# A change to a kernel

A Trainium2 kernel in raw Bass. Each change is traced through the code before it is run; then its result is given, and at the end why.

## The inputs

The reference program's inputs, by name, type and shape:

~~~text
x: float32 [4096, 256]
adj: float32 [4096, 4096]
L0_gnn_W: float32 [256, 256]
L0_gnn_b: float32 [256]
L1_gnn_W_sa: float32 [256, 256]
L1_gnn_a_sa: float32 [1, 512]
L1_gnn_W_gcnb: float32 [256, 256]
L1_gnn_b_gcnb: float32 [256]
L1_gnn_Wa: float32 [1, 512]
L1_gnn_ba: float32 [1]
L1_gnn_Wb: float32 [1, 512]
L1_gnn_bb: float32 [1]
~~~

## The kernel

This version passes the check below. Parts that the changes do not touch are left out, as marked.

~~~python
from contextlib import ExitStack
import concourse.bass as bass
from concourse import mybir
ALU = mybir.AluOpType
ACT = mybir.ActivationFunctionType
F32 = mybir.dt.float32
F32R = mybir.dt.float32r
U8 = mybir.dt.uint8
P = 128
CHUNK = 512
TPB = CHUNK // P
PACK = 4
EPS_NORM = 1e-5
EPS_SUM = 1e-5
SLOPE = 0.01
ZERO = 48.0
SLOTS = 6
XS_SLOTS = 2
EM_SLOTS = 4
EH_SLOTS = 4
AF_SLOTS = 4
EPI = [2, 8, 14, 20]
LOGITS, GATES, GATED, TANH, RESIDUAL, NORMED = 5, 6, 7, 8, 9, 11
OWN = 7
AHEAD = 4
ONES = P
SHIFT = 1.0 / 15.0
FOLD = -1.0 / 240.0
TILE0 = 8
AGGR0 = 3
LEAD = 2
XT_SLOTS = 3
TILE1 = 7
GATED_LINKS = 4
def two_layer_graph_kernel(nc, x, adj, W0, b0, Wsa, asa, Wg, bg, Wa, ba, Wb, bb, out):
    N, D = x.shape
    NT = N // P
    NB = N // CHUNK
    NG = NT // PACK
    NQ = NT // 2
    KC = D // P
    QUARTER = N // 4
    SPILL = NB - SLOTS
    ROUND = XS_SLOTS * PACK
    UNITS = 4
    JU = NT // UNITS
    x1_dram = nc.dram_tensor("x1_parts", [N, 2 * D], F32, kind="Internal").ap()
    sl_dram = nc.dram_tensor("s_left", [NT, P], F32, kind="Internal").ap()
    spill_dram = nc.dram_tensor("adj_spill", [SPILL, P, NG * CHUNK], F32, kind="Internal").ap()
    with ExitStack() as ctx:
        place = [(nc.sbuf_base + 31) // 32 * 32]
        def sb(name, shape, dt, at=None):
            size = mybir.dt.size(dt)
            for n in shape[1:]:
                size *= n
            size = (size + 31) // 32 * 32
            if at is None:
                at = place[0]
                place[0] += size
            assert at + size <= nc.sbuf_usable_end, (name, at + size - nc.sbuf_usable_end)
            return nc.alloc_sbuf_tensor_at(name, shape, dt, offset=at), at, at + size
        def keep(name, shape, dt):
            return sb(name, shape, dt)[0]
        def sem(name):
            return ctx.enter_context(nc.semaphore(name))
        adjw, a_adjw, _ = sb("adjw", [P, SLOTS, NG, CHUNK], F32)
        ident = keep("ident", [P, P], F32)
        nsr = keep("nsr", [P, NT], F32)
        qsr = keep("qsr", [P, NT], F32)
        degq = keep("degq", [P, 2, 4], F32)
        degs = keep("degs", [P, 2, 4], F32)
        rdeg = keep("rdeg", [P, 4, 2], F32)
        dots = keep("dots", [P, 4, NT], F32)
        consts = keep("consts", [P, 5], F32)
        gbias = keep("gbias", [P, 2], F32)
        stats = keep("stats", [P, 2, 6], F32)
        mv = keep("mv", [P, 2, 2], F32)
        vare = keep("vare", [P, 2], F32)
        rstd = keep("rstd", [P, 2], F32)
        lg = keep("lg", [P, 2, 2], F32)
        eg = keep("eg", [P, 2, 2], F32)
        gc = keep("gc", [P, 2, 2], F32)
        gr = keep("gr", [P, 2, 2], F32)
        row_sb = keep("row_sb", [P, 4], F32)
        den_sb, shift = row_sb[:, 0:2], row_sb[:, 2:4]
        xones = keep("xones", [P, NT], F32)
        b0B = keep("b0B", [P, D], F32)
        VB = keep("VB", [P, 4, D], F32)
        X, a_X, _ = sb("X", [P, NT, 2 * D], F32R)
        X_in, _, _ = sb("X_in", [P, NT, 2 * D], F32, at=a_X)
        raw, a_raw, _ = sb("raw", [P, 4, QUARTER], F32)
        rowb, a_rowb, _ = sb("rowb", [P, 2, N], U8)
        af0, a_af0, _ = sb("af0", [P, UNITS, JU * P], F32R)
        xT_hi, _, at = sb("xT_hi", [P, XT_SLOTS, 2 * D], F32R, at=a_adjw)
        xT_lo, _, at = sb("xT_lo", [P, XT_SLOTS, 2 * D], F32R, at=at)
        W0_in, _, _ = sb("W0_in", [P, KC, 2 * D], F32, at=at)
        W0s, _, at = sb("W0s", [P, KC, 2 * D], F32R, at=at)
        assert at <= a_adjw + NG * CHUNK * mybir.dt.size(F32)
        xres = keep("xres", [P, 4, D], F32)
        pre = keep("pre", [P, 2, D], F32)
        u = keep("u", [P, D], F32)
        x1p = keep("x1p", [P, 2, 2 * D], F32R)
        unit_size = JU * 2 * D * mybir.dt.size(F32)
        xs, _, at = sb("xs", [P, XS_SLOTS, PACK, 2 * D], F32R, at=a_raw)
        assert at <= a_rowb
        slB0, _, at = sb("slB0", [P, CHUNK], F32, at=a_rowb)
        slT1, _, at = sb("slT1", [NT, P], F32, at=at)
        assert at <= a_af0
        af, _, at = sb("af", [P, AF_SLOTS, CHUNK], F32R, at=a_X)
        em, _, at = sb("em", [P, EM_SLOTS, CHUNK], F32, at=at)
        assert at <= a_X + unit_size
        ehi, _, at = sb("ehi", [P, EH_SLOTS, CHUNK], F32R, at=a_X + unit_size)
        elo, _, at = sb("elo", [P, EH_SLOTS, CHUNK], F32R, at=at)
        assert at <= a_X + 2 * unit_size
        a_slB = a_X + 2 * unit_size
        slB, _, at = sb("slB", [P, NB - 1, CHUNK], F32, at=a_X + 2 * unit_size)
        xe, _, at = sb("xe", [P, 2, 2 * D], F32, at=at)
        w, _, at = sb("w", [P, 2, D], F32, at=at)
        r, _, at = sb("r", [P, 2, D], F32, at=at)
        res, _, at = sb("res", [P, 2, D], F32, at=at)
        esl, _, at = sb("esl", [P, NT], F32, at=at)
        epsrow, _, at = sb("epsrow", [P, NT], F32, at=at)
        gatex, _, at = sb("gatex", [P, NT, 2], F32, at=at)
        assert at <= a_raw
        xe4, _, at = sb("xe4", [P, TPB, 2 * D], F32, at=a_slB)
        ones4, _, at = sb("ones4", [P, P], F32, at=at)
        w4, _, at = sb("w4", [P, TPB, D], F32, at=a_X)
        r4, _, at = sb("r4", [P, TPB, D], F32, at=at)
        lg4, _, at = sb("lg4", [P, TPB, 2], F32, at=at)
        eg4, _, at = sb("eg4", [P, TPB, 2], F32, at=at)
        gc4, _, at = sb("gc4", [P, TPB, 2], F32, at=at)
# ... lines 132 to 139 left out
        DG = D + 2
        def parts(name, n):
            whole, at, _ = sb(name, [P, KC, n], F32)
            return whole, keep(name + "_hi", [P, KC, n], F32R), sb(name + "_lo", [P, KC, n], F32R, at=at)[0]
        otA_hi, otA_lo, otE_hi, otE_lo = (keep(name, [P, KC, CHUNK], F32R)
                                          for name in ("otA_hi", "otA_lo", "otE_hi", "otE_lo"))
        fold, _, _ = sb("fold", [P, KC, P], F32, at=a_af0)
        Wsa_sb, Wsa_hi, Wsa_lo = parts("Wsa_sb", DG)
        Wg_sb, Wg_hi, Wg_lo = parts("Wg_sb", DG)
        bgB = keep("bgB", [P, D], F32)
        late = a_adjw + 3 * NG * CHUNK * mybir.dt.size(F32)
        Wsa_0, _, at = sb("Wsa_0", [P, KC, D], F32, at=late)
# ... lines 152 to 155 left out
        bank = [ctx.enter_context(nc.psum_tensor(f"bank{i}", [P, CHUNK], F32)) for i in range(8)]
        fold_ps = [bank[4][:, 0:D], bank[5][:, 0:D + 2]]
        turned, xT_ps, z_ps, prep_ps = bank[2:4], bank[4:7], bank[0:2], bank[7]
        junk = bank[7][:, :].rearrange("p (a n) -> p a n", a=2)
        accA, accE = bank[2:4], bank[0:2]
        e1x = bank[6:8]
        qE, qA = [bank[4]] * TPB, [bank[5]] * TPB
        qE_last, qA_last = [bank[4], bank[6], bank[0], bank[1]], [bank[5], bank[7], bank[2], bank[3]]
        s_const = sem("s_const")
        s_past = sem("s_past")
# ... lines 166 to 191 left out
        s_pl = sem("s_pl")
        s_c0 = sem("s_c0")
        s_rstd0 = sem("s_rstd0")
        s_in = [sem(f"s_in{i}") for i in range(4)]
        s_x1 = sem("s_x1")
        s_dots = sem("s_dots")
        s_x1out = [sem(f"s_x1out{i}") for i in range(2)]
        s_slt = sem("s_slt")
# ... lines 200 to 217 left out
        s_wd = sem("s_wd")
        s_shift = sem("s_shift")
        s_foldc = sem("s_foldc")
        s_fold = sem("s_fold")
# ... lines 222 to 261 left out
        def on_all(row):
            return row.broadcast_to([P, row.shape[-1]])
        def past(eng):
            eng.sem_inc(s_past, 1)
        def after(eng, semaphore, value):
            if not isinstance(value, int) or value > 0:
                eng.wait_ge(semaphore, value)
        def tile_of(m):
            first = SLOTS * TPB
            if isinstance(m, int) and m < NT - first:
                return first + m
            return m - (NT - first)
        def rows_of(m, t):
            return bass.ds((m - t) * P + t, P, PACK)
        def slot_of(s):
            if isinstance(s, int) and s < SPILL:
                return SLOTS - SPILL + s
            return s - SPILL
        def group_of(s):
            return (s + SLOTS) % NG
        def columns(first, last):
            return slice(first * PACK, last * PACK)
        EARLY = ((0, NG - SPILL - 2), (NG - SPILL, NG))
        LATE = (NG - SPILL - 2, NG - SPILL)
        LATE_STEP = 13
        LATE_TILES = (NG - 2) * PACK
        SL_STEP = 11
        def there(m):
            return not isinstance(m, int) or 0 <= m < NT
        def flat(ap):
            return ap.rearrange("p a n -> p (a n)")
        block = ctx.enter_context(nc.Block())
        @block.sync
        def _(sp):
            def raw_quarter(m, t, q):
                after(sp, s_conv, 4 * m + q - 3)
                past(sp)
                sp.dma_start(raw[:, q, :], adj[rows_of(tile_of(m), t), q * QUARTER:(q + 1) * QUARTER])\
                    .then_inc(s_raw[q], 16)
            def raw_in(m, t):
                for q in range(4):
                    raw_quarter(m, t, q)
            def vectors_in(done, pairs):
                for dst, src in pairs:
                    sp.dma_start(dst, src).then_inc(done, 16)
# ... lines 307 to 326 left out
            def tile_in(m, i):
                nt = tile_of(m)
                after(sp, s_x1, m - 3)
                past(sp)
                sp.dma_start(xres[:, i, :], x[rows_of(nt, i), :]).then_inc(s_in[i], 16)
            def tile_out(m, t):
                nt, i = tile_of(m), t % 2
                sp.wait_ge(s_fix, 2 * m + 2)
                past(sp)
                sp.dma_start(x1_dram[rows_of(nt, t), :], x1p[:, i, :].bitcast(F32)).then_inc(s_x1out[i], 16)
            def spill(k):
                sp.wait_ge(s_word, 2 * TPB * (k + 1))
                sp.dma_start(spill_dram[k], adjw[:, slot_of(k), :, :].rearrange("p a n -> p (a n)"))\
                    .then_inc(s_spill, 16)
            def stream(m, t):
                if there(m):
                    raw_in(m, t)
                if there(m - 5):
                    tile_out(m - 5, (t - 5) % TPB)
                if there(m - 1):
                    tile_in(m - 1, (t - 1) % 4)
                for k in range(SPILL):
                    if isinstance(m, int) and m == TPB * (k + 1) + 2:
                        spill(k)
            def sl_out(half, first, last):
                sp.wait_ge(s_slc, half + 1)
                sp.dma_start(sl_dram[first:last, :], (slT0, slT1)[half][0:last - first, :]).then_inc(s_slout, 16)
# ... lines 354 to 362 left out
            def xs_in(n, s):
                after(sp, s_step, PACK * (n - XS_SLOTS + 1))
                past(sp)
                T, i = group_of(s), s % XS_SLOTS
                sp.dma_start(flat(xs[:, i, :, :]).bitcast(F32), x1_dram[T * PACK * P:(T + 1) * PACK * P, :]
                             .rearrange("(p b) d -> p (b d)", b=PACK)).then_inc(s_xs[i], 16)
            def sl_rows(first, last):
                return on_all(sl_dram[first:last, :].rearrange("t p -> (t p)").rearrange("(o n) -> o n", o=1))
            def xe_in(nt, t):
                after(sp, s_mv, nt - 1)
                past(sp)
                sp.dma_start(xe[:, t % 2, :], x1_dram[rows_of(nt, t), :]).then_inc(s_xe[t % 2], 16)
            def res_out(nt, t):
                sp.wait_ge(s_res, nt + 1)
                past(sp)
                sp.dma_start(out[rows_of(nt, t), :], res[:, t % 2, :]).then_inc(s_out[t % 2], 16)
# ... lines 379 to 412 left out
            def back(k):
                sp.wait_ge(s_af, NT * (k + 1))
                sp.dma_start(adjw[:, k, :, :].rearrange("p a n -> p (a n)"), spill_dram[k]).then_inc(s_back, 16)
            def block_streams(p, k, first=False):
                g0 = p * NG + NG
                for T in range(NG):
                    xs_in(g0 + T, T)
                    if T == 2 and k is not None:
                        back(k)
                    if T == 1 and not first:
                        res_out(p * TPB - 1, TPB - 1)
                    for t in range(TPB):
                        if T == (t if t < 2 else (EPI[t - 2] + RESIDUAL) // PACK + 1):
                            xe_in(p * TPB + t, t)
                        if t < TPB - 1 and T == min((EPI[t] + NORMED) // PACK + 1, NG - 1):
                            res_out(p * TPB + t, t)
            for p in range(SPILL):
                block_streams(p, p, p == 0)
            with sp.Fori(SPILL, NB - 1) as p:
                block_streams(p, None)
            last = (NB - 1) * TPB
            res_out(last - 1, TPB - 1)
# ... lines 435 to 447 left out
        def _(pool):
# ... lines 449 to 455 left out
            def degrees(m, t):
                i, d = t % 2, degs[:, t % 2, :]
                def link(ins, k):
                    ins.then_inc(s_rdeg, 1)
                    pool.wait_ge(s_rdeg, 5 * m + k)
                pool.wait_ge(s_conv, 4 * m + 4)
                after(pool, s_pl, 2 * (m - 3))
                link(pool.tensor_tensor(d[:, 0:2], degq[:, i, 0:2], degq[:, i, 2:4], ALU.add), 1)
                link(pool.tensor_tensor(d[:, 2:3], d[:, 0:1], d[:, 1:2], ALU.add), 2)
# ... lines 465 to 468 left out
            def norm_scale(i, seen, value, done, count):
                pool.wait_ge(seen, value)
                pool.tensor_tensor(vare[:, i:i + 1], mv[:, i, 1:2], consts[:, 2:3], ALU.add).then_inc(done, 1)
                pool.wait_ge(done, 2 * count + 1)
                pool.tensor_tensor(rstd[:, i:i + 1], vare[:, i:i + 1], consts[:, 0:1], ALU.pow).then_inc(done, 1)
            def own_z(m, t):
                i = t % 2
                if isinstance(m, int) and m == 0:
                    pool.wait_ge(s_lo, NQ)
                    pool.wait_ge(s_vb, 16 * 5)
                after(pool, s_pl, 2 * (m - 1))
                z = X[:, bass.ds(tile_of(m), 1), :].rearrange("p a n -> p (a n)").bitcast(F32)
                past(pool)
                pool.tensor_tensor(pre[:, i, :], z[:, 0:D], z[:, D:2 * D], ALU.add).then_inc(s_self, 1)
                pool.wait_ge(s_self, 2 * m + 1)
                pool.wait_ge(s_rdeg, 5 * m + 5)
                past(pool)
                pool.tensor_scalar(pre[:, i, :], pre[:, i, :], rdeg[:, t, 1:2], 0.0, ALU.mult, ALU.add)\
                    .then_inc(s_self, 1)
                pool.wait_ge(s_self, 2 * m + 2)
                pool.tensor_tensor(pre[:, i, :], pre[:, i, :], b0B[:, :], ALU.add).then_inc(s_pre, 1)
            def fix(m, i):
                hi, lo = x1p[:, i, ONES:ONES + 1], x1p[:, i, D + ONES:D + ONES + 1]
                pool.wait_ge(s_x1, m + 1)
                past(pool)
                pool.tensor_tensor(xones[:, bass.ds(tile_of(m), 1)], hi.bitcast(F32), lo.bitcast(F32), ALU.add)\
                    .then_inc(s_fix, 1)
                pool.wait_ge(s_fix, 2 * m + 1)
                pool.tensor_tensor(x1p[:, i, :].rearrange("p (a n) -> p a n", n=D)[:, :, ONES],
                                   consts[:, 3:5], consts[:, 3:5], ALU.mult).then_inc(s_fix, 1)
            def tile(m, t):
                if there(m):
                    degrees(m, t)
                if there(m - 2):
                    norm_scale(t % 2, s_c0, TILE0 * (m - 2) + AGGR0, s_rstd0, m - 2)
                if there(m):
                    own_z(m, t)
                if there(m - 2):
                    fix(m - 2, t % 2)
            for m in range((SPILL + 1) * TPB):
                tile(m, m % TPB)
            with pool.Fori(SPILL + 1, NB) as s:
                for t in range(TPB):
                    tile(s * TPB + t, t)
            tile(NT, 0)
            def low(n, k):
                pool.wait_ge(s_ehi, n + 1)
                after(pool, s_step, n - EH_SLOTS + 1)
                pool.tensor_tensor(elo[:, k % EH_SLOTS, :], em[:, k % EM_SLOTS, :],
                                   ehi[:, k % EH_SLOTS, :].bitcast(F32), ALU.subtract).then_inc(s_elo, 1)
            def own_rows(p, nt, t):
                i = t % 2
                pool.wait_ge(s_xe[i], 32 * p + 16 * (t // 2) + 16)
                pool.tensor_tensor(xe[:, i, ONES:ONES + 1], xones[:, bass.ds(nt, 1)],
                                   xe[:, i, D + ONES:D + ONES + 1], ALU.add).then_inc(s_xf, 1)
            for k in range(NT):
                low(k, k)
                if k == 5:
                    norm_scale(1, s_c0, TILE0 * (NT - 1) + AGGR0, s_rstd0, NT - 1)
                if k == 9:
                    fix(NT - 1, 1)
                if k == 20:
                    pool.wait_ge(s_x1out[0], 16 * NT // 2)
                    pool.wait_ge(s_x1out[1], 16 * NT // 2)
                    pool.memset(fold[:, :, :], FOLD).then_inc(s_foldc, 1)
                    pool.wait_ge(s_foldc, 1)
                    pool.memset(fold[0:1, 1, :], 1.0 / 16.0).then_inc(s_foldc, 1)
                if k == 29:
                    pool.wait_ge(s_wsum, 2 * KC)
                    pool.memset(Wsa_sb[0:1, 1, 0:D], 0.0).then_inc(s_wd, 1)
                    pool.memset(Wg_sb[0:1, 1, :], 0.0).then_inc(s_wd, 1)
                    pool.memset(Wsa_sb[:, 0, D:DG], 0.0).then_inc(s_wd, 1)
                    pool.memset(Wsa_sb[:, 1, D + 1:DG], 0.0).then_inc(s_wd, 1)
                    pool.tensor_copy(Wsa_sb[:, 1, D:D + 1], ident[:, 0:1]).then_inc(s_wd, 1)
            with pool.Fori(0, NB - 1) as p:
                for k in range(NT):
                    low(p * NT + NT + k, k)
                    for t in range(TPB):
                        if k == EPI[t] + OWN:
                            own_rows(p, p * TPB + t, t)
                        if k == EPI[t] + RESIDUAL:
                            norm_scale(t % 2, s_mv, p * TPB + t + 1, s_rstd1, p * TPB + t)
            last = (NB - 1) * TPB
            pool.memset(ones4[:, :], 1.0).then_inc(s_one4, 1)
            pool.wait_ge(s_xe4, 16 * TPB)
            pool.tensor_tensor(xe4[:, :, ONES], xones[:, last:last + TPB], xe4[:, :, D + ONES], ALU.add)\
                .then_inc(s_xl4, 1)
            for t in range(TPB):
                pool.wait_ge(s_xl4, 1 + t)
                pool.tensor_scalar(xe4[:, t, D:2 * D], xe4[:, t, D:2 * D], 0.5, None, ALU.add).then_inc(s_xl4, 1)
                pool.wait_ge(s_xl4, 2 + t)
                pool.tensor_tensor(xe4[:, t, 0:D], xe4[:, t, 0:D], xe4[:, t, D:2 * D], ALU.add).then_inc(s_x4, 1)
            for t in range(TPB):
                pool.wait_ge(s_mv4, t + 1)
                pool.tensor_tensor(vr4[:, t:t + 1], mv4[:, t, 1:2], consts[:, 2:3], ALU.add).then_inc(s_vr4, 1)
                if t < TPB - 1:
                    pool.tensor_tensor(nm4[:, t, 0:1], mv4[:, t, 0:1], consts[:, 1:2], ALU.mult).then_inc(s_nv4, 1)
                pool.wait_ge(s_vr4, t + 1)
                pool.tensor_tensor(rs4[:, t:t + 1], vr4[:, t:t + 1], consts[:, 0:1], ALU.pow).then_inc(s_rs4, 1)
                if t < TPB - 1:
                    pool.wait_ge(s_nv4, t + 1)
                    pool.wait_ge(s_rs4, t + 1)
                    pool.tensor_tensor(nm4[:, t, 1:2], nm4[:, t, 0:1], rs4[:, t:t + 1], ALU.mult).then_inc(s_nm4, 1)
        @block.scalar
        def _(act):
            def to_bytes(m, t, q):
                act.wait_ge(s_raw[q], 16 * m + 16)
                if q == 0:
                    after(act, s_turn, 2 * m - 2)
                    after(act, s_rdeg, 5 * m - 5)
                past(act)
                act.activation(rowb[:, t % 2, q * QUARTER:(q + 1) * QUARTER], raw[:, q, :], ACT.Copy,
                               bias=ZERO, accum_out=degq[:, t % 2, q:q + 1]).then_inc(s_conv, 1)
            def copy_words(m, slot, t, h):
                act.wait_ge(s_turn, 2 * m + h + 1)
                act.copy(adjw[:, bass.ds(slot, 1), h * NG // 2:(h + 1) * NG // 2, t * P:(t + 1) * P]
                         .rearrange("p a g i -> p (a g) i"),
                         turned[h][:, :].rearrange("p (g i) -> p g i", i=P)).then_inc(s_word, 1)
            def x_high(q):
                act.wait_ge(s_xt, q + 1)
                after(act, s_z, q - XT_SLOTS + 1)
                act.copy(xT_hi[:, q % XT_SLOTS, :], xT_ps[q % XT_SLOTS][:, :]).then_inc(s_xth, 1)
            def z_high(q):
                act.wait_ge(s_z, q + 1)
                act.copy(X[:, 2 * q:2 * q + 2, 0:D], z_ps[q % 2][:, :].rearrange("p (a n) -> p a n", a=2))\
                    .then_inc(s_hi, 1)
            def tile(m, t, prev):
                if there(m):
                    to_bytes(m, t, 0)
                    to_bytes(m, t, 1)
                copy_words(m - 1, prev, (t - 1) % TPB, 0)
                if there(m):
                    to_bytes(m, t, 2)
                    to_bytes(m, t, 3)
                copy_words(m - 1, prev, (t - 1) % TPB, 1)
# ... lines 604 to 625 left out
            def sl_copy(half, n, turned_sl):
                act.wait_ge(s_slt, half + 1)
                act.copy((slT0, slT1)[half][0:n, :], turned_sl[0:n, 0:P]).then_inc(s_slc, 1)
            def chunk_tiles(s):
                for t in range(TPB):
                    tile(s * TPB + t, t, slot_of(s - 1 if t == 0 else s))
            act.wait_ge(s_spill, 16 * SPILL)
            chunk_tiles(SPILL + 1)
            for t in range(TPB):
                tile((SPILL + 2) * TPB + t, t, slot_of(SPILL + (1 if t == 0 else 2)))
                if t == 1:
                    sl_copy(0, TPB, bank[6])
            with act.Fori(SPILL + 3, NB - 1) as s:
                chunk_tiles(s)
# ... lines 640 to 642 left out
            def tables(first, last):
                act.activation(qsr[:, columns(first, last)], dots[:, 1, columns(first, last)], ACT.Exp, scale=-SLOPE)\
                    .then_inc(s_tabe, 1)
            def step(n, sl, slot, k, first=False):
                T, b = group_of(k // PACK), k % PACK
                after(act, s_afu, n - AF_SLOTS + 1)
                chunk = adjw[:, bass.ds(slot, 1), T:T + 1, :].bitcast(U8)\
                    .rearrange("p a g (i b) -> p (a g i) b", b=PACK)[:, :, b]
                act.activation(af[:, k % AF_SLOTS, :], chunk, ACT.Copy, bias=-ZERO).then_inc(s_af, 1)
                after(act, s_em, n if first else n - 1)
                if not isinstance(n, int):
                    past(act)
                act.activation(e1x[0 if first else k % 2][:, :], sl, ACT.Exp,
                               bias=nsr[:, T * PACK + b:T * PACK + b + 1], scale=SLOPE - 1.0).then_inc(s_e1, 1)
                if not isinstance(n, int) or n > 0:
                    high(n, k)
            def high(n, k):
                act.wait_ge(s_em, n)
                after(act, s_step, n - EH_SLOTS)
                act.copy(ehi[:, (k - 1) % EH_SLOTS, :], em[:, (k - 1) % EM_SLOTS, :]).then_inc(s_ehi, 1)
            act.wait_ge(s_dots, LATE_TILES)
            for first, last in EARLY:
                tables(first, last)
# ... lines 666 to 668 left out
            for k in range(NT):
                step(k, slB0[:, :], 0, k, True)
                if k == SL_STEP + 4:
                    sl_copy(1, NT - TPB, bank[7])
                if k == LATE_STEP:
                    act.wait_ge(s_dots, NT)
                    tables(*LATE)
                    act.activation(esl[:, :], dots[:, 0, :], ACT.Exp, scale=SLOPE).then_inc(s_tabe, 1)
# ... lines 677 to 683 left out
            def high_parts(count):
                after(act, s_q, count * TPB)
                for c in range(KC):
                    if c == 0:
# ... lines 688 to 697 left out
            def gates(nt, i):
                act.wait_ge(s_lg, nt + 1)
                act.activation(eg[:, i, :], lg[:, i, :], ACT.Exp, scale=-1.0).then_inc(s_eg, 1)
            def tanh(nt, i):
                act.wait_ge(s_w1, nt + 1)
                act.activation(w[:, i, :], w[:, i, :], ACT.Tanh, scale=0.5).then_inc(s_th, 1)
            def block_steps(p, slot):
                n0 = p * NT + NT
                for k in range(NT):
                    if k == AHEAD - 1:
                        high_parts(p)
                    step(n0 + k, flat(slB[:, bass.ds(p, 1), :]), slot, k)
                    for t in range(TPB):
                        if k == EPI[t] + GATES:
                            gates(p * TPB + t, t % 2)
                        if k == EPI[t] + TANH:
                            tanh(p * TPB + t, t % 2)
# ... lines 715 to 722 left out
            def gates4(t):
                act.wait_ge(s_lg4, t + 1)
                act.activation(eg4[:, t, :], lg4[:, t, :], ACT.Exp, scale=-1.0).then_inc(s_eg4, 1)
            def scaled4(t):
                act.wait_ge(s_gr4, t + 1)
                act.activation(w4[:, t, :], qA_last[t][:, 0:D], ACT.Copy, scale=gr4[:, t, 1:2]).then_inc(s_wA4, 1)
            def tanh4(t):
                act.wait_ge(s_w4, t + 1)
                act.activation(w4[:, t, :], w4[:, t, :], ACT.Tanh, scale=0.5).then_inc(s_th4, 1)
            def normed4(t):
                act.wait_ge(s_r4, t + 1)
                act.wait_ge(s_nm4, t + 1)
                act.activation(w4[:, t, :], r4[:, t, :], ACT.Identity, bias=nm4[:, t, 1:2], scale=rs4[:, t:t + 1])\
                    .then_inc(s_res4, 1)
# ... lines 737 to 752 left out
        def _(dve):
            def x_low(q):
                dve.wait_ge(s_xth, q + 1)
                after(dve, s_z, q - XT_SLOTS + 1)
                i = q % XT_SLOTS
                dve.tensor_tensor(xT_lo[:, i, :], xT_ps[i][:, :], xT_hi[:, i, :].bitcast(F32), ALU.subtract)\
                    .then_inc(s_xtl, 1)
            def z_low(q):
                tiles = slice(2 * q, 2 * q + 2)
                dve.wait_ge(s_hi, q + 1)
                dve.tensor_tensor(X[:, tiles, D:2 * D], z_ps[q % 2][:, :].rearrange("p (a n) -> p a n", a=2),
                                  X[:, tiles, 0:D].bitcast(F32), ALU.subtract).then_inc(s_lo, 1)
            def column_dots(a):
                if a == 0:
                    dve.wait_ge(s_w2, 16 * 3)
                for c in range(KC):
                    after(dve, s_prep, 2 * a + c - 1)
                    dve.scalar_tensor_tensor(out=junk[:, c, :], in0=Wsa_0[:, c, :], scalar=1.0,
                                             in1=aB[:, a, :], op0=ALU.mult, op1=ALU.mult,
                                             accum_out=lg[:, a, c:c + 1]).then_inc(s_prep, 1)
            def diagonals():
                dve.wait_ge(s_prep, 4)
                dve.wait_ge(s_const, 8)
                for a in range(2):
                    for c in range(KC):
                        dve.tensor_scalar(diag[:, 2 * a + c, :], ident[:, :], lg[:, a, c:c + 1], None, ALU.mult)\
                            .then_inc(s_prep, 1)
            def to_float(m, slot, t, unit):
                dve.wait_ge(s_word, 2 * m + unit // 2 + 1)
                after(dve, s_mm, UNITS * (m - 1) + unit + 1)
                g = JU // PACK
                dve.tensor_scalar(
                    af0[:, unit, :].rearrange("p (g b i) -> p g b i", g=g, b=PACK),
                    adjw[:, bass.ds(slot, 1), unit * g:(unit + 1) * g, t * P:(t + 1) * P].bitcast(U8)
                    .rearrange("p a g (i b) -> p (a g) b i", b=PACK),
                    -ZERO, None, ALU.add).then_inc(s_af0, 1)
            def combined(m, t):
                c, ui, own, sums = m * TILE0, u[:, :], pre[:, t % 2, :], bank[t % 2]
                dve.wait_ge(s_mm, UNITS * m + UNITS)
                dve.wait_ge(s_pre, m + 1)
                after(dve, s_dots, m)
                dve.scalar_tensor_tensor(out=ui, in0=sums[:, 0:D], scalar=rdeg[:, t, 0:1], in1=own,
                                         op0=ALU.mult, op1=ALU.add).then_inc(s_pl, 2)
                dve.wait_ge(s_in[t], 4 * (m - t) + 16)
                dve.wait_ge(s_pl, 2 * m + 2)
                dve.scalar_tensor_tensor(out=ui, in0=ui, scalar=0.0, in1=xres[:, t, :],
                                         op0=ALU.max, op1=ALU.add).then_inc(s_c0, 1)
            def moments(m, t):
                i, c = t % 2, m * TILE0
                dve.wait_ge(s_c0, c + 1)
                dve.bn_stats(stats[:, i, :], u[:, :]).then_inc(s_c0, 1)
                dve.wait_ge(s_c0, c + 2)
                past(dve)
                dve.bn_aggr(mv[:, i, :], stats[:, i, :]).then_inc(s_c0, 1)
            def dot(m, t, v):
                if v >= 2:
                    dve.wait_ge(s_c0, m * TILE0 + 4 + v)
                dve.scalar_tensor_tensor(
                    out=junk[:, v % 2, :], in0=u[:, :], scalar=1.0, in1=VB[:, v, :],
                    op0=ALU.mult, op1=ALU.mult,
                    accum_out=dots[:, v:v + 1, bass.ds(tile_of(m), 1)].rearrange("p a b -> p (a b)"))\
                    .then_inc(s_c0 if v < 3 else s_dots, 1)
            def normed(m, t):
                i, c = t % 2, m * TILE0
                ui = u[:, :]
                dve.wait_ge(s_rstd0, 2 * m + 2)
                dve.tensor_scalar(ui, ui, mv[:, i, 0:1], rstd[:, i:i + 1], ALU.subtract, ALU.mult)\
                    .then_inc(s_c0, 1)
                after(dve, s_x1out[i], 8 * (m - i))
                dve.wait_ge(s_c0, c + 4)
                dve.tensor_scalar(shift[:, i:i + 1], u[:, ONES:ONES + 1], SHIFT, None, ALU.mult).then_inc(s_shift, 1)
                dve.wait_ge(s_shift, m + 1)
                dve.tensor_scalar(x1p[:, i, 0:D], ui, shift[:, i:i + 1], None, ALU.add).then_inc(s_c0, 1)
                dot(m, t, 0)
                dve.wait_ge(s_c0, c + 5)
                dve.scalar_tensor_tensor(out=x1p[:, i, D:2 * D], in0=ui, scalar=shift[:, i:i + 1],
                                         in1=x1p[:, i, 0:D].bitcast(F32), op0=ALU.add, op1=ALU.subtract)\
                    .then_inc(s_x1, 1)
                dot(m, t, 1)
            def tile(m, slot, t):
                e = (t - 2) % TPB
                if there(m - 2):
                    combined(m - 2, e)
                to_float(m, slot, t, 0)
                if there(m - 2):
                    moments(m - 2, e)
                to_float(m, slot, t, 1)
                if there(m - 2):
                    normed(m - 2, e)
                to_float(m, slot, t, 2)
                if there(m - 2):
                    dot(m - 2, e, 2)
                    dot(m - 2, e, 3)
                to_float(m, slot, t, 3)
            dve.wait_ge(s_w0h, 1)
            dve.tensor_tensor(W0s[:, :, D:2 * D], W0_in[:, :, D:2 * D], W0s[:, :, 0:D].bitcast(F32), ALU.subtract)\
                .then_inc(s_w0l, 1)
            x_low(0)
            x_low(1)
            z_low(0)
            x_low(LEAD)
            for q in range(NQ):
                if 0 < q < NQ - LEAD:
                    x_low(q + LEAD)
                if q > 0:
                    z_low(q)
                if q in (7, 8):
                    column_dots(q - 7)
                if q == 9:
                    diagonals()
                if q == 11:
                    dve.wait_ge(s_prep_pe, 1)
                    dve.tensor_copy(VB[:, 0:2, :], prep_ps[:, :].rearrange("p (a n) -> p a n", a=2))\
                        .then_inc(s_prep, 1)
                if q >= 12:
# ... lines 868 to 877 left out
            def tables(first, last):
                dve.tensor_scalar(nsr[:, columns(first, last)], dots[:, 1, columns(first, last)], -1.0, None,
                                  ALU.mult).then_inc(s_tab, 1)
            def step(n, k, first=False):
                col = group_of(k // PACK) * PACK + k % PACK
                dve.wait_ge(s_e1, n + 1)
                dve.wait_ge(s_af, n + 1)
                after(dve, s_elo, n - EM_SLOTS + 1)
                dve.scalar_tensor_tensor(out=em[:, k % EM_SLOTS, :], in0=e1x[0 if first else k % 2][:, :],
                                         scalar=qsr[:, col:col + 1], in1=af[:, k % AF_SLOTS, :].bitcast(F32),
                                         op0=ALU.min, op1=ALU.mult).then_inc(s_em, 1)
            def low_parts(count):
                banks = [*zip(accA, (otA_hi, ) * KC, (otA_lo, ) * KC), *zip(accE, (otE_hi, ) * KC, (otE_lo, ) * KC)]
                for k, (acc_ps, hi, lo) in enumerate(banks):
                    c = k % KC
                    dve.wait_ge(s_oh, 2 * KC * count + 3 + k)
                    dve.tensor_tensor(lo[:, c, :], acc_ps[:, :], hi[:, c, :].bitcast(F32), ALU.subtract)\
                        .then_inc(s_ol, 1)
            def logits(nt, t, qE=qE, qA=qA):
                i = t % 2
                dve.wait_ge(s_q, nt + 1)
                dve.tensor_tensor(lg[:, i, :], qA[t][:, D:DG],
                                  gatex[:, bass.ds(nt, 1), :].rearrange("p a b -> p (a b)"), ALU.add)\
                    .then_inc(s_lg, 1)
                dve.tensor_tensor(den_sb[:, i:i + 1], qE[t][:, D:D + 1], epsrow[:, bass.ds(nt, 1)], ALU.add)\
                    .then_inc(s_den, 1)
            def chained(start, side, stage, k):
                dve.wait_ge(s_c1, start + (stage - 1) * side + k + 1)
            def gated_sum(tiles, start, qE=qE, qA=qA):
                side = len(tiles)
                for nt, t in tiles:
                    dve.wait_ge(s_eg, nt + 1)
                    dve.wait_ge(s_den, nt + 1)
                    dve.tensor_scalar(gc[:, t % 2, :], eg[:, t % 2, :], 1.0, None, ALU.add).then_inc(s_c1, 1)
                for k, (nt, t) in enumerate(tiles):
                    chained(start, side, 1, k)
                    dve.tensor_tensor(gc[:, t % 2, 0:1], gc[:, t % 2, 0:1], den_sb[:, t % 2:t % 2 + 1], ALU.mult)\
                        .then_inc(s_c1, 1)
                for k, (nt, t) in enumerate(tiles):
                    chained(start, side, 2, k)
                    dve.reciprocal(gr[:, t % 2, :], gc[:, t % 2, :]).then_inc(s_c1, 1)
                for k, (nt, t) in enumerate(tiles):
                    chained(start, side, 3, k)
                    dve.tensor_scalar(w[:, t % 2, :], qE[t][:, 0:D], gr[:, t % 2, 0:1], None, ALU.mult)\
                        .then_inc(s_c1, 1)
                for k, (nt, t) in enumerate(tiles):
                    chained(start, side, 4, k)
                    dve.scalar_tensor_tensor(out=w[:, t % 2, :], in0=qA[t][:, 0:D], scalar=gr[:, t % 2, 1:2],
                                             in1=w[:, t % 2, :], op0=ALU.mult, op1=ALU.add).then_inc(s_qr, 1)
                for nt, t in tiles:
                    dve.wait_ge(s_qr, nt + 1)
                    dve.scalar_tensor_tensor(out=w[:, t % 2, :], in0=bgB[:, :], scalar=gr[:, t % 2, 1:2],
                                             in1=w[:, t % 2, :], op0=ALU.mult, op1=ALU.add).then_inc(s_w1, 1)
            def residual(tiles, start):
                side = len(tiles)
                for nt, t in tiles:
                    i = t % 2
                    dve.wait_ge(s_th, nt + 1)
                    dve.wait_ge(s_xf, nt + 1)
                    dve.scalar_tensor_tensor(out=r[:, i, :], in0=w[:, i, :], scalar=0.5, in1=xe[:, i, 0:D],
                                             op0=ALU.mult, op1=ALU.add).then_inc(s_c1, 1)
                for k, (nt, t) in enumerate(tiles):
                    i = t % 2
                    chained(start, side, 1, k)
                    dve.scalar_tensor_tensor(out=r[:, i, :], in0=xe[:, i, D:2 * D], scalar=0.5, in1=r[:, i, :],
                                             op0=ALU.add, op1=ALU.add).then_inc(s_c1, 1)
                for k, (nt, t) in enumerate(tiles):
                    chained(start, side, 2, k)
                    dve.bn_stats(stats[:, t % 2, :], r[:, t % 2, :]).then_inc(s_c1, 1)
                for k, (nt, t) in enumerate(tiles):
                    chained(start, side, 3, k)
                    past(dve)
                    dve.bn_aggr(mv[:, t % 2, :], stats[:, t % 2, :]).then_inc(s_mv, 1)
            def normalise(p, nt, t):
                i = t % 2
                dve.wait_ge(s_rstd1, 2 * nt + 2)
                after(dve, s_out[i], 32 * p + 16 * (t // 2))
                dve.tensor_scalar(res[:, i, :], r[:, i, :], mv[:, i, 0:1], rstd[:, i:i + 1],
                                  ALU.subtract, ALU.mult).then_inc(s_res, 1)
            dve.wait_ge(s_dots, LATE_TILES)
            for first, last in EARLY:
                tables(first, last)
            a, b = (NT - 2) % TPB, (NT - 1) % TPB
            combined(NT - 2, a)
            moments(NT - 2, a)
            normed(NT - 2, a)
            dot(NT - 2, a, 2)
            dot(NT - 2, a, 3)
            dve.wait_ge(s_tabe, len(EARLY))
            step(0, 0, True)
            step(1, 1, True)
            combined(NT - 1, b)
            for k in range(2, NT):
                step(k, k, True)
                if k == 4:
                    moments(NT - 1, b)
                if k == 7:
                    normed(NT - 1, b)
                if k == 9:
                    dot(NT - 1, b, 2)
                    dot(NT - 1, b, 3)
                if k == 28:
                    for f, (whole, n) in enumerate(((Wsa_sb, D), (Wg_sb, DG))):
                        dve.wait_ge(s_fold, f + 1)
                        for c in range(KC):
                            dve.tensor_tensor(whole[:, c, 0:n], fold_ps[f], whole[:, c, 0:n], ALU.add)\
                                .then_inc(s_wsum, 1)
                if k == LATE_STEP:
                    dve.wait_ge(s_dots, NT)
                    tables(*LATE)
                    for a in range(2):
                        dve.tensor_scalar(gatex[:, :, a], dots[:, 2 + a, :], gbias[:, a:a + 1], None, ALU.add)\
                            .then_inc(s_tab, 1)
                if k == LATE_STEP + 4:
                    dve.wait_ge(s_tabe, len(EARLY) + 2)
                    dve.tensor_scalar(epsrow[:, :], esl[:, :], EPS_SUM, None, ALU.mult).then_inc(s_tab, 1)
            dve.wait_ge(s_tab, len(EARLY) + 4)
            dve.wait_ge(s_wd, 5)
            dve.wait_ge(s_w3, 16 * 5)
            for k, (whole, hi, lo) in enumerate(((Wsa_sb, Wsa_hi, Wsa_lo), (Wg_sb, Wg_hi, Wg_lo))):
                dve.wait_ge(s_oh, k + 1)
                dve.tensor_tensor(lo[:, :, :], whole[:, :, :], hi[:, :, :].bitcast(F32), ALU.subtract)\
                    .then_inc(s_ol, 1)
            def block_steps(p):
                n0 = p * NT + NT
# ... lines 1003 to 1021 left out
            def logits4(t):
                dve.wait_ge(s_qA4, t + 1)
                dve.tensor_tensor(lg4[:, t, :], qA_last[t][:, D:DG], gatex[:, last + t, :], ALU.add).then_inc(s_lg4, 1)
            def gates4(t):
                dve.wait_ge(s_eg4, t + 1)
                dve.tensor_scalar(gc4[:, t, :], eg4[:, t, :], 1.0, None, ALU.add).then_inc(s_gc4, 1)
                dve.wait_ge(s_gc4, t + 1)
                dve.reciprocal(gr4[:, t, 1:2], gc4[:, t, 1:2]).then_inc(s_gr4, 1)
            def sums4(t):
                dve.wait_ge(s_qE4, t + 1)
                dve.scalar_tensor_tensor(out=gc4[:, t, 0:1], in0=qE_last[t][:, D:D + 1],
                                         scalar=epsrow[:, last + t:last + t + 1], in1=gc4[:, t, 0:1],
                                         op0=ALU.add, op1=ALU.mult).then_inc(s_gd4, 1)
                dve.wait_ge(s_gd4, t + 1)
                dve.reciprocal(gr4[:, t, 0:1], gc4[:, t, 0:1]).then_inc(s_ge4, 1)
            def gated4(t):
                dve.wait_ge(s_wA4, t + 1)
                dve.wait_ge(s_ge4, t + 1)
                dve.scalar_tensor_tensor(out=w4[:, t, :], in0=qE_last[t][:, 0:D], scalar=gr4[:, t, 0:1],
                                         in1=w4[:, t, :], op0=ALU.mult, op1=ALU.add).then_inc(s_w4, 1)
            def residual4(t):
                dve.wait_ge(s_th4, t + 1)
                dve.wait_ge(s_x4, t + 1)
                dve.scalar_tensor_tensor(out=r4[:, t, :], in0=w4[:, t, :], scalar=0.5, in1=xe4[:, t, 0:D],
                                         op0=ALU.mult, op1=ALU.add).then_inc(s_r4, 1)
                dve.wait_ge(s_r4, t + 1)
                dve.bn_stats(st4[:, t, :], r4[:, t, :]).then_inc(s_st4, 1)
                dve.wait_ge(s_st4, t + 1)
                dve.bn_aggr(mv4[:, t, :], st4[:, t, :]).then_inc(s_mv4, 1)
# ... lines 1051 to 1071 left out
            dve.wait_ge(s_rs4, t + 1)
            dve.tensor_scalar(w4[:, t, :], r4[:, t, :], mv4[:, t, 0:1], rs4[:, t:t + 1], ALU.subtract, ALU.mult)\
                .then_inc(s_res4b, 1)
        @block.tensor
        def _(pe):
            def occupied(count):
                for _ in range(count):
                    pe.matmul(bank[3][:, 0:P], ones[:, :], ones[:, :], start=True, stop=True)
            pe.wait_ge(s_const, 2)
            occupied(8)
            pe.wait_ge(s_const, 8)
            def turn(m, i, h):
                words = rowb[:, i, :].bitcast(F32)
                pe.wait_ge(s_conv, 4 * m + 2 * h + 2)
                after(pe, s_word, 2 * m + h - 1)
                for g in range(NG // 2):
                    col = (h * NG // 2 + g) * P
                    ins = pe.transpose(turned[h][:, g * P:(g + 1) * P], words[:, col:col + P], ident[:, :])
                ins.then_inc(s_turn, 1)
            def sum_unit(m, i, unit):
                pe.wait_ge(s_af0, UNITS * m + unit + 1)
                if unit == 0:
                    after(pe, s_pl, 2 * (m - 1))
                if isinstance(m, int) and m == 0:
                    pe.wait_ge(s_lo, NQ if unit == UNITS - 1 else NQ - 1)
                for j in range(JU):
                    for part in range(2):
                        ins = pe.matmul(bank[i][:, 0:D], af0[:, unit, j * P:(j + 1) * P],
                                        X[:, unit * JU + j, part * D:(part + 1) * D],
                                        start=(unit == 0 and j == 0 and part == 0),
                                        stop=(unit == UNITS - 1 and j == JU - 1 and part == 1))
                ins.then_inc(s_mm, 1)
            def turn_sl(first, last, tiles_done, turned_sl):
                pe.wait_ge(s_dots, tiles_done)
                pe.transpose(turned_sl[0:last - first, 0:P], dots[:, 0, first:last], ident[:, :]).then_inc(s_slt, 1)
            def tile(m, i):
                if there(m):
                    for h in range(2):
                        turn(m, i, h)
                for unit in range(UNITS):
                    sum_unit(m - 1, (i - 1) % 2, unit)
            def turn_x(q):
                if q % 2 == 0:
                    pe.wait_ge(s_xin[q // 2], 16)
                if q == 1:
                    pe.wait_ge(s_xin0b, 16)
                after(pe, s_xtl, q - XT_SLOTS + 1)
                out_ps = xT_ps[q % XT_SLOTS]
                for a in range(2):
                    for c in range(KC):
                        ins = pe.transpose(out_ps[:, a * D + c * P:a * D + (c + 1) * P],
                                           X_in[:, 2 * q + a, D + c * P:D + (c + 1) * P], ident[:, :])
                ins.then_inc(s_xt, 1)
            def project(q):
# ... lines 1126 to 1128 left out
                pe.wait_ge(s_xtl, q + 1)
                after(pe, s_lo, q - 1)
                for a in range(2):
                    for c in range(KC):
                        at = slice(a * D + c * P, a * D + (c + 1) * P)
                        for left, right in ((xT_hi, 0), (xT_hi, D), (xT_lo, 0)):
                            ins = pe.matmul(z_ps[q % 2][:, a * D:(a + 1) * D], left[:, i, at],
                                            W0s[:, c, right:right + D], start=(c == 0 and left is xT_hi and right == 0),
                                            stop=(c == KC - 1 and left is xT_lo), skip_group_check=True)
                ins.then_inc(s_z, 1)
# ... lines 1139 to 1168 left out
            def source(k):
                tile = xs[:, k // PACK % XS_SLOTS, k % PACK, :]
                return ([tile[:, c * P:(c + 1) * P] for c in range(KC)],
                        [tile[:, D + c * P:D + (c + 1) * P] for c in range(KC)])
# ... lines 1173 to 1232 left out
            def block_steps(p):
                n0, c0 = p * NT + NT, p * per + per
                for k in range(NT):
                    for lead in ((0, 1) if k == 0 else () if k == 1 else (k, )):
                        step_A(n0 + lead, lead, c0 + 16 * (lead // ROUND) + 16, p)
                    step_E(n0 + k, k, p)
                    for t in range(TPB):
                        if k == EPI[t]:
                            weights(p, p * TPB + t, t)
            block_steps(0)
            with pe.Fori(1, NB - 1) as p:
                block_steps(p)
            def product3(out_ps, a_hi, a_lo, w_hi, w_lo, t, more):
                for c in range(KC):
                    for a, b in ((a_hi, w_hi), (a_hi, w_lo), (a_lo, w_hi)):
                        ins = pe.matmul(out_ps[:, 0:DG], a[:, c, t * P:(t + 1) * P], b[:, c, :],
                                        start=(c == 0 and b is w_hi and a is a_hi),
                                        stop=(c == KC - 1 and a is a_lo and not more), skip_group_check=True)
                return ins
            def part_A(t):
                product3(qA_last[t], otA_hi, otA_lo, Wg_hi, Wg_lo, t, True)
                pe.matmul(qA_last[t][:, 0:D], ones4[0:1, :], bgB[0:1, :], start=False, stop=True,
                          skip_group_check=True).then_inc(s_qA4, 1)
            def part_E(t):
                product3(qE_last[t], otE_hi, otE_lo, Wsa_hi, Wsa_lo, t, False).then_inc(s_qE4, 1)
# ... lines 1258 to 1271 left out
_INS = ['x', 'adj', 'L0_gnn_W', 'L0_gnn_b', 'L1_gnn_W_sa', 'L1_gnn_a_sa', 'L1_gnn_W_gcnb', 'L1_gnn_b_gcnb',
        'L1_gnn_Wa', 'L1_gnn_ba', 'L1_gnn_Wb', 'L1_gnn_bb']
_OUTS = [((4096, 256), 'float32')]
def kernel(**inputs):
# ... lines 1276 to 1281 left out
    for name in _INS:
        a = _np.ascontiguousarray(inputs[name])
        arrays[f"in_{name}_dram"] = a
        args.append(nc.dram_tensor(f"in_{name}_dram", a.shape, _mybir.dt.from_np(a.dtype), kind="ExternalInput").ap())
    for i, (shape, dtype) in enumerate(_OUTS):
        dt = _mybir.dt.from_np(_np.dtype(dtype))
        args.append(nc.dram_tensor(f"out_{i}_dram", shape, dt, kind="ExternalOutput").ap())
# ... lines 1289 to 1293 left out
~~~

## The check

Each version is built for the chip and then run in the instruction-level simulator with its race detector on. The run must end, and the outputs must be finite and agree with the reference within bounds. A version can fail by a data race, a semaphore race, a deadlock, NaN or inf, wrong values, a read of memory that it has not written, or a refusal by the build. The simulator fills memory that was never written with NaN and refuses most reads of bytes that still belong to an earlier tile.

## Change 1, to the kernel above

~~~diff
--- before.py
+++ after.py
@@ -98,7 +98,7 @@
         assert at <= a_adjw + NG * CHUNK * mybir.dt.size(F32)
         xres = keep("xres", [P, 4, D], F32)
         pre = keep("pre", [P, 2, D], F32)
-        u = keep("u", [P, D], F32)
+        u = keep("u", [P, 2, D], F32)
         x1p = keep("x1p", [P, 2, 2 * D], F32R)
         unit_size = JU * 2 * D * mybir.dt.size(F32)
         xs, _, at = sb("xs", [P, XS_SLOTS, PACK, 2 * D], F32R, at=a_raw)
@@ -503,7 +503,7 @@
                     norm_scale(t % 2, s_c0, TILE0 * (m - 2) + AGGR0, s_rstd0, m - 2)
                 if there(m):
                     own_z(m, t)
-                if there(m - 2):
+                if there(m - 2) and not (isinstance(m, int) and m == NT):
                     fix(m - 2, t % 2)
             for m in range((SPILL + 1) * TPB):
                 tile(m, m % TPB)
@@ -525,6 +525,8 @@
                 low(k, k)
                 if k == 5:
                     norm_scale(1, s_c0, TILE0 * (NT - 1) + AGGR0, s_rstd0, NT - 1)
+                if k == 2:
+                    fix(NT - 2, 0)
                 if k == 9:
                     fix(NT - 1, 1)
                 if k == 20:
@@ -787,10 +789,10 @@
                     .rearrange("p a g (i b) -> p (a g) b i", b=PACK),
                     -ZERO, None, ALU.add).then_inc(s_af0, 1)
             def combined(m, t):
-                c, ui, own, sums = m * TILE0, u[:, :], pre[:, t % 2, :], bank[t % 2]
+                c, ui, own, sums = m * TILE0, u[:, t % 2, :], pre[:, t % 2, :], bank[t % 2]
                 dve.wait_ge(s_mm, UNITS * m + UNITS)
                 dve.wait_ge(s_pre, m + 1)
-                after(dve, s_dots, m)
+                after(dve, s_dots, m - 1)
                 dve.scalar_tensor_tensor(out=ui, in0=sums[:, 0:D], scalar=rdeg[:, t, 0:1], in1=own,
                                          op0=ALU.mult, op1=ALU.add).then_inc(s_pl, 2)
                 dve.wait_ge(s_in[t], 4 * (m - t) + 16)
@@ -800,35 +802,41 @@
             def moments(m, t):
                 i, c = t % 2, m * TILE0
                 dve.wait_ge(s_c0, c + 1)
-                dve.bn_stats(stats[:, i, :], u[:, :]).then_inc(s_c0, 1)
+                dve.bn_stats(stats[:, i, :], u[:, i, :]).then_inc(s_c0, 1)
                 dve.wait_ge(s_c0, c + 2)
                 past(dve)
                 dve.bn_aggr(mv[:, i, :], stats[:, i, :]).then_inc(s_c0, 1)
-            def dot(m, t, v):
+            def dot(m, t, v, more=0):
                 if v >= 2:
-                    dve.wait_ge(s_c0, m * TILE0 + 4 + v)
+                    dve.wait_ge(s_c0, m * TILE0 + 4 + v + more)
                 dve.scalar_tensor_tensor(
-                    out=junk[:, v % 2, :], in0=u[:, :], scalar=1.0, in1=VB[:, v, :],
+                    out=junk[:, v % 2, :], in0=u[:, t % 2, :], scalar=1.0, in1=VB[:, v, :],
                     op0=ALU.mult, op1=ALU.mult,
                     accum_out=dots[:, v:v + 1, bass.ds(tile_of(m), 1)].rearrange("p a b -> p (a b)"))\
                     .then_inc(s_c0 if v < 3 else s_dots, 1)
-            def normed(m, t):
+            def row_and_high(m, t):
                 i, c = t % 2, m * TILE0
-                ui = u[:, :]
+                ui = u[:, i, :]
                 dve.wait_ge(s_rstd0, 2 * m + 2)
                 dve.tensor_scalar(ui, ui, mv[:, i, 0:1], rstd[:, i:i + 1], ALU.subtract, ALU.mult)\
                     .then_inc(s_c0, 1)
                 after(dve, s_x1out[i], 8 * (m - i))
                 dve.wait_ge(s_c0, c + 4)
-                dve.tensor_scalar(shift[:, i:i + 1], u[:, ONES:ONES + 1], SHIFT, None, ALU.mult).then_inc(s_shift, 1)
+                dve.tensor_scalar(shift[:, i:i + 1], u[:, i, ONES:ONES + 1], SHIFT, None, ALU.mult).then_inc(s_shift, 1)
                 dve.wait_ge(s_shift, m + 1)
                 dve.tensor_scalar(x1p[:, i, 0:D], ui, shift[:, i:i + 1], None, ALU.add).then_inc(s_c0, 1)
+            def low_and_dots(m, t):
+                i, c = t % 2, m * TILE0
+                ui = u[:, i, :]
                 dot(m, t, 0)
                 dve.wait_ge(s_c0, c + 5)
                 dve.scalar_tensor_tensor(out=x1p[:, i, D:2 * D], in0=ui, scalar=shift[:, i:i + 1],
                                          in1=x1p[:, i, 0:D].bitcast(F32), op0=ALU.add, op1=ALU.subtract)\
                     .then_inc(s_x1, 1)
                 dot(m, t, 1)
+            def normed(m, t):
+                row_and_high(m, t)
+                low_and_dots(m, t)
             def tile(m, slot, t):
                 e = (t - 2) % TPB
                 if there(m - 2):
@@ -960,15 +968,17 @@
             a, b = (NT - 2) % TPB, (NT - 1) % TPB
             combined(NT - 2, a)
             moments(NT - 2, a)
-            normed(NT - 2, a)
-            dot(NT - 2, a, 2)
-            dot(NT - 2, a, 3)
             dve.wait_ge(s_tabe, len(EARLY))
             step(0, 0, True)
+            row_and_high(NT - 2, a)
+            combined(NT - 1, b)
             step(1, 1, True)
-            combined(NT - 1, b)
+            low_and_dots(NT - 2, a)
             for k in range(2, NT):
                 step(k, k, True)
+                if k == 2:
+                    dot(NT - 2, a, 2, 1)
+                    dot(NT - 2, a, 3, 1)
                 if k == 4:
                     moments(NT - 1, b)
                 if k == 7:
~~~

### Trace

**1. The diff by hunk.**
- `u` becomes `[P, 2, D]`, 1 KiB more per partition.
- Pool `tile(NT, 0)` drops `fix(NT - 2, 0)`, and the `low` loop gains it at k == 2.
- `combined` uses `u[:, t % 2, :]`, and its wait becomes `s_dots >= m - 1`.
- `moments`, `dot` and `normed` index `u` by slot. `dot` gains `more`.
- `normed` splits into `row_and_high` and `low_and_dots`.
- The VectorE tail is reordered: combined and moments of NT-2, step 0, row_and_high(NT-2), combined(NT-1), step 1, low_and_dots(NT-2), step 2, then dots 2 and 3 with `more` = 1.

**2. Space and overlay.** With D = 256 and N = 4096, the large tensors in bytes are adjw 98304, X 65536, raw 16384, rowb 8192, af0 16384, xres 4096, pre 2048, u 2048, x1p 4096, VB 4096 and b0B 1024. The small ones add about 1888. The sum is 224096 plus `sbuf_base`. The Trainium skill gives 229376 active bytes. It also names a 16 KiB scratch, but the old sum of 223072 already passes beyond that, so the scratch must be smaller here. About 5280 bytes less the base remain.

The later `keep` calls (otA and so on, 25728 bytes) could not fit behind this, so `place` must be reset in lines 132 to 139. The fold overlay suggests a_af0. On that reading, relative to a_af0 + 16384, Wg_sb is at 4160 to 6240, Wg_hi at 6240 to 8320 and bgB at 8320 to 9344. u moves from 6144..7168 to 6144..8192, and x1p from 7168 to 8192.

Does a late tensor now meet a new owner? Wg_sb still meets only the first 96 bytes of u. Wg_hi met u and x1p before and still does. bgB met x1p slots 0 and 1 and now meets slot 0 only. The kinds of neighbour do not grow. The late end of 25728 stays under the first layout's 28672. The DMA waits for Wg_sb and bgB are left out.

**3. u slots.** Tile m writes slot m % 2, last used by m-2. Is `s_dots >= m - 1` enough? `dot(m-2, .., 3)` is the (m-1)th increment of `s_dots`, so it is. For m = 2 the wait is 1, met by tile 0; m = 31 waits for 30, met by tile 29 in the main loop. The low-half read of u signals only `s_x1`, but it precedes dot 3 on VectorE, whose queue the Trainium skill's PSUM page gives as strict FIFO. The old code leaned on the same order for this read.

**4. junk slot 1.** The old `s_dots >= m` also ordered dot 3 of m-1 before dot 1 of m; both write `junk[:, 1, :]`. Is this now open? Before dot 1 of m, VectorE waits `s_c0 >= c + 5`. That needs increments from combined, moments and the high half of m, all queued after dot 3 of m-1. A completed later instruction on the FIFO queue covers the earlier one. Slot 0 stays counted through `s_c0`. Closed on that order.

**5. s_c0 in the tail.** Let c = 8*30 = 240.
- combined(30): 241; moments: 242, 243; row_and_high: 244, 245.
- combined(31), second op: 246.
- low_and_dots: dot 0 is 247, dot 1 is 248.
- dot 2 waits 240+4+2+1 = 247, which is dot 0 done (junk 0), and gives 249. dot 3 waits 248, which is dot 1 done (junk 1).
- moments(31) waits 248+1 = 249 and gives 250, 251. Pool waits 8*31+3 = 251.

Can Pool's wait for 243 be met wrongly? Increment 244 needs `s_rstd0 >= 62`, which Pool gives after 243. Can 251 be early? Only bn_aggr(31) supplies it. normed(31) waits 252 and 253, which its own two ops give. The counts close.

**6. Deadlock over the moved fix.** Pool runs norm_scale(30), low 0, 1, 2, then fix(30), which needs `s_x1 >= 31`. low(2) needs `s_ehi >= 3`; its `s_step` threshold is -1, so there is no wait. ScalarE's high(3, 3) needs `s_em >= 3`, which is VectorE step 2, and its `s_step` threshold is -1. The af write of step 3 has `s_afu` threshold 0. VectorE step 2 has `s_elo` threshold -1 and follows low_and_dots, which raises `s_x1` to 31. So fix(30) needs no aggregation step of TensorE, and tile_out(30) on sync follows it. If sync issues later xs loads behind that output, no cycle forms. low(4) is the first to need `s_step >= 1`, and it comes after fix(30).

**7. combined(31) before step 1.** It waits `s_mm` 128, `s_pre` 32, `s_dots` 30 and `s_in[3]` 128. TensorE's last sum needs `s_pl >= 60` (combined(29)) and af0 of tile 31, both already issued. Pool own_z(31) needs `s_pl >= 60`. tile_in(31) waits `s_x1 >= 28`. None of these needs VectorE step 1 or low_and_dots(30). Could step 0 need something later? ScalarE step 0 needs no em, and high begins at step 1. Closed.

**8. x1p, shift, stats.** row_and_high(30) waits `s_x1out[0] >= 240`, fifteen outputs, the last of tile 28; its fix is in Pool's tile(30). combined(31) touches neither `x1p` nor `shift`. low_and_dots reads shift slot 0 and x1p slot 0, covered by `s_shift` and by 245. fix(30) writes x1p[0] after `s_x1`, and normed(31) writes x1p[1]. stats and mv slot 1 are written only at k = 4. The `s_fix` order is tile 30 at k = 2, then tile 31 at k = 9, giving 61, 62, 63, 64 as its waits expect. At k == 20 Pool still waits 256 on both output semaphores.

**9. PSUM.** Bank 1 is read by combined(31) earlier than before, so TensorE's aggregation into accE has no new reader to collide with. Its wait lies in step_E, left out. Junk in bank 7 is used for tile 30 after step 2, still well before tile 31's dots at k = 9 and the step-15 copy. Steps 0 to 2 use bank 6 only. turn_sl's call for half 1 is left out.

**10. Operands.** Every changed operand is a 2-D slice `[P, D]` or a `[P, 1]` scalar, in the same memories as before, fp32. In the printed lines u is reached only in combined, moments, dot and the split normed, and all are converted.

**11. Weighing.** No printed line gives a fault. The riskiest new access is dot 1's write to junk slot 1 without the old `s_dots >= m`, closed by `s_c0 >= c + 5` and FIFO order. Behind it stand the shared `s_c0` counts, closed by `more` = 1, and the overlay of u, whose DMA waits are unseen. The forecast is that the version passes.

Verdict before the run: it passes the check (chance of passing: 82 in 100).

### Result

The version passed the check. It also gave the right result on a Trainium2 chip.

## Why change 1 passed

A near version failed with a data race:

~~~text
RaceCondition: Single-core race (core 0)
WRITE(bank7) without proper synchronization with prior op WRITE(bank7) which is DVE instruction #544, but this WRITE is only synchronized with DVE instructions through #543.
Prior Instruction I-5435 : DVE TensorScalarPtr out=[dt.float32@bank7_set:[[512, 128], [1, 256]], dt.float32@dots_56_set+22:[[128, 128], [1, 1]]] in=[dt.float32@u_82_set:[[512, 128], [1, 256]], 1, dt.float32@VB_70_set:[[1024, 128], [1, 256]]] op0=AluOpType.mult reverse0=False op1=AluOpType.mult reverse1=False apply_transpose=False is_tensor_scalar_addr=False is_scalar_tensor_tensor=True is_tensor_tensor_scan=False negate_second_output=False  update:S[s_c0]++1
[cut]
~~~

From that version to this one:

~~~diff
--- before.py
+++ after.py
@@ -807,7 +807,7 @@
                 past(dve)
                 dve.bn_aggr(mv[:, i, :], stats[:, i, :]).then_inc(s_c0, 1)
-            def dot(m, t, v):
+            def dot(m, t, v, more=0):
                 if v >= 2:
-                    dve.wait_ge(s_c0, m * TILE0 + 4 + v)
+                    dve.wait_ge(s_c0, m * TILE0 + 4 + v + more)
                 dve.scalar_tensor_tensor(
                     out=junk[:, v % 2, :], in0=u[:, t % 2, :], scalar=1.0, in1=VB[:, v, :],
@@ -978,6 +978,6 @@
                 step(k, k, True)
                 if k == 2:
-                    dot(NT - 2, a, 2)
-                    dot(NT - 2, a, 3)
+                    dot(NT - 2, a, 2, 1)
+                    dot(NT - 2, a, 3, 1)
                 if k == 4:
                     moments(NT - 1, b)
~~~

The easiest break is the shared `s_c0` count in the VectorE tail. Tile 30 has c = 240. Its high half gives 245, then `combined(NT - 1, b)` is issued before `low_and_dots` and takes 246. Dots 0 and 1 therefore give 247 and 248.

Without `more`, dot 2 waits 240+4+2 = 246, which does not cover dot 0. Both write `junk[:, 0, :]` in bank 7.

The message names this prior write. `dots_56_set+22` is row v = 0, column `tile_of(30)` = 22, with `update:S[s_c0]++1`: dot 0 of tile 30, #544, while the later write is synchronized only through #543. The later write is cut off, but is likely dot 2, since its wait is what the differing lines change.

`dot(NT - 2, a, 2, 1)` waits 247 and `dot(NT - 2, a, 3, 1)` waits 248, so each covers the earlier writer of its junk slot.

The deciding rule comes from the message: VectorE program order alone does not excuse two overlapping writes, and a wait is credited with instructions "through" a number. That crediting also supports `s_dots >= m - 1` for the u slots and `s_c0 >= c + 5` for junk slot 1. The near version on a chip: not run.

The trace in hindsight. The forecast was right. Step 5 decided it: "dot 2 waits 240+4+2+1 = 247, which is dot 0 done (junk 0)". The near version's message confirms that this is the pair needing the wait. Step 11 ranked dot 1's write to junk slot 1 as riskiest; the demonstrated break is in slot 0, which step 5 had closed.

Step 9 is false in "Junk in bank 7 is used for tile 30 after step 2": `low_and_dots(NT - 2, a)` issues dots 0 and 1 after step 1, before step 2; only dots 2 and 3 follow step 2. It is also false in "tile 31's dots at k=9": `normed(NT - 1, b)` issues dots 0 and 1 of tile 31 at k == 7, and only dots 2 and 3 come at k == 9.

Step 4 is false for m = 31 in "all queued after dot 3 of m-1": `combined(NT - 1, b)` is queued before dot 3 of tile 30. Its conclusion still holds, because the moments and the high half of tile 31 are queued after that dot, and the wait for 253 needs them.

Step 2 guessed the reset of `place` and left the DMA waits for Wg_sb and bgB unseen; step 6 left sync's order conditional, and step 9 left step_E unseen. The pass settles these for the simulator, and this version also ran right on the chip.

To carry over. When another tile's instructions that increment a shared semaphore are moved between one tile's instructions, recount every later literal wait and check that it still covers the last writer of each reused scratch slot, even on one engine.
